# A change to a kernel

A Trainium2 kernel in raw Bass. Each change is traced through the code before it is run; then its result is given, and at the end why.

## The inputs

From the reference program:

~~~python
kernel_name = 'mk_xattn_ffn_d1_seqx_r8_b68cb5'
~~~

The reference program's inputs, by name, type and shape:

~~~text
x: float32 [8, 256, 128]
ctx_1024: float32 [8, 256, 128]
L0_xattn_W_Q: float32 [128, 128]
L0_xattn_W_K: float32 [128, 128]
L0_xattn_W_V: float32 [128, 128]
L0_xattn_W_O: float32 [128, 128]
L0_ffn_Wr: float32 [128, 8]
L0_ffn_br: float32 [8]
L0_ffn_W1: float32 [8, 128, 256]
L0_ffn_b1: float32 [8, 256]
L0_ffn_W2: float32 [8, 256, 128]
L0_ffn_b2: float32 [8, 128]
~~~

## The kernel

This version passes the check below. Parts that the changes do not touch are left out, as marked.

~~~python
from contextlib import ExitStack
import concourse.bass as bass
from concourse import mybir
F32 = mybir.dt.float32
F32R = mybir.dt.float32r
U32 = mybir.dt.uint32
ALU = mybir.AluOpType
ACT = mybir.ActivationFunctionType
AX = mybir.AxisListType
P = 128
EPS = 1e-5
def build(nc, x, ctx_t, w_attn, wr, br, w1, b1_t, w2, b2, out):
    B, S, D = x.shape
    H, DH = 8, D // 8
    E, HID = w1.shape[0], w1.shape[2]
    TT = S // P
    HC = HID // P
    PAIRS = H // 2
    UNITS = TT * TT
# ... lines 20 to 26 stand in the diff
            return stack.enter_context(nc.sbuf_tensor(name, shape, dt))
        def ps(name, shape, dt=F32):
            return stack.enter_context(nc.psum_tensor(name, shape, dt))
        def sem(name):
            return stack.enter_context(nc.semaphore(name))
        ident = sb("ident", [P, P])
# ... lines 33 to 35 left out
        w_qkvo = sb("w_qkvo", [P, 4, D])
# ... lines 37 to 47 left out
        ctxT_in = sb("ctxT_in", [P, S])
        ln1_stats = sb("ln1_stats", [P, TT, 6])
        ln1_mv = sb("ln1_mv", [P, TT, 2])
        ln1_var = sb("ln1_var", [P, TT])
        ln1_rstd = sb("ln1_rstd", [P, TT])
        xn = sb("xn", [P, TT, D])
        xnT = sb("xnT", [P, S])
        q_parts = sb("q_parts", [P, 2, S], F32R)
        k_parts = sb("k_parts", [P, 2, S], F32R)
        k_stack = sb("k_stack", [P, PAIRS, S], F32R)
        q_stack = sb("q_stack", [P, PAIRS, 2, S], F32R)
        v_pad = sb("v_pad", [P, TT, H, 32])
# ... lines 60 to 71 stand in the diff
        x1 = sb("x1", [P, TT, D])
        ln2_stats = sb("ln2_stats", [P, TT, 6])
        ln2_mv = sb("ln2_mv", [P, TT, 2])
        ln2_var = sb("ln2_var", [P, TT])
        ln2_rstd = sb("ln2_rstd", [P, TT])
        x1n = sb("x1n", [P, TT, D])
        x1T_hi = sb("x1T_hi", [P, S], F32R)
        x1T_lo = sb("x1T_lo", [P, S], F32R)
# ... lines 80 to 89 left out
        gate_sum = sb("gate_sum", [P, TT])
        gate_rcp = sb("gate_rcp", [P, TT])
        gates = sb("gates", [P, TT, E])
# ... lines 93 to 106 stand in the diff
            sem("ln1_step"), sem("ln1_var_made"), sem("ln1_rstd_made"), sem("xn_made"))
        xnT_done, xnT_taken = sem("xnT_done"), sem("xnT_taken")
        q_done, q_hi_made, q_lo_made, q_spilled = (
# ... lines 110 to 116 stand in the diff
            sem("sum_step"), sem("sum_made"), sem("log_made"), sem("rcp_made"), sem("attn_made"))
        av_done, heads_taken, wo_done, x1_made = (
            sem("av_done"), sem("heads_taken"), sem("wo_done"), sem("x1_made"))
        ln2_step, ln2_var_made, ln2_rstd_made, x1n_made = (
            sem("ln2_step"), sem("ln2_var_made"), sem("ln2_rstd_made"), sem("x1n_made"))
        x1T_done, x1T_hi_made, x1T_lo_made = sem("x1T_done"), sem("x1T_hi_made"), sem("x1T_lo_made")
# ... lines 123 to 142 stand in the diff
            def load_prepare(b):
                wait(sp, xn_made, b)
                sp.dma_start(x_ln[:], x[b].rearrange("(t p) d -> p t d", p=P)).then_inc(x_ln_in, 16)
                wait(sp, v_done, b)
                sp.dma_start(ctxT_in[:], ctx_t[b]).then_inc(ctx_in, 16)
# ... lines 148 to 188 stand in the diff
            sp.dma_start(wr_sb[:], wr).then_inc(small_in, 16)
            sp.dma_start(br_sb[:], br.unsqueeze(0).to_broadcast([P, E])).then_inc(small_in, 16)
            sp.dma_start(b1_sb[:], b1_t).then_inc(small_in, 16)
# ... lines 192 to 230 stand in the diff
                        score_ps[:, u % 2, 2 * j * P:(2 * j + 2) * P], k_stack[:, j, kt * P:(kt + 1) * P],
                        q_stack[:, j, :, qt * P:(qt + 1) * P], start=(j % 2 == 0), stop=True,
                        skip_group_check=True)
                mm.then_inc(scores_done, 1)
            def subtract_max(b, u):
                pe.wait_ge(max_made, UNITS * b + u + 1)
                m4 = shift_m[:, u % 2, :].unsqueeze(1).to_broadcast([P, BANK // P, P])
# ... lines 238 to 252 stand in the diff
                            h = 2 * g + odd
                            mm = nc.tensor.matmul(misc_ps[32 * g:32 * g + 32, 0:S], v_pad[:, kt, h, :],
# ... lines 255 to 270 stand in the diff
            def route(b):
                pe.wait_ge(x1T_hi_made, b + 1)
                pe.wait_ge(x1T_lo_made, b + 1)
                if isinstance(b, int) and b == 0:
                    pe.wait_ge(wr_hi_made, 1)
                    pe.wait_ge(wr_lo_made, 1)
                for t in range(TT):
                    for n, (xt, w) in enumerate(((x1T_lo, wr_lo), (x1T_lo, wr_hi), (x1T_hi, wr_lo), (x1T_hi, wr_hi))):
# ... lines 279 to 380 stand in the diff
            pe.wait_ge(small_in, 64)
            pipeline(pe, step)
        @block.scalar
        def _(act):
            def take(dst, src, done, b, made):
                act.wait_ge(done, b + 1)
                nc.scalar.activation(dst, src, ACT.Copy).then_inc(made, 1)
            def take_xnT(b):
                wait(act, q_done, b)
                take(xnT[:], misc_ps[:, 0:S], xnT_done, b, xnT_taken)
            def take_q_hi(b):
# ... lines 392 to 416 stand in the diff
            def take_x1T_hi(b):
                wait(act, h_done, E * b)
                take(x1T_hi[:], misc_ps[:, 0:S], x1T_done, b, x1T_hi_made)
# ... lines 420 to 487 stand in the diff
        def _(dve):
            def norm_stats(src, stats, step_sem):
                for t in range(TT):
                    op = nc.vector.bn_stats(stats[:, t, :], src[:, t, :])
                op.then_inc(step_sem, 1)
            def norm_var(b, stats, mv, var, step_sem, var_made):
                for t in range(TT):
                    op = nc.vector.bn_aggr(mv[:, t, :], stats[:, t, :])
                op.then_inc(step_sem, 1)
                dve.wait_ge(step_sem, 2 * b + 2)
                nc.vector.tensor_scalar(var[:], mv[:, :, 1], EPS, None, ALU.add).then_inc(var_made, 1)
            def norm_apply(src, mv, rstd, dst, made):
                for t in range(TT):
                    op = nc.vector.tensor_scalar(dst[:, t, :], src[:, t, :], mv[:, t, 0:1], rstd[:, t:t + 1],
                                                 ALU.subtract, ALU.mult)
                op.then_inc(made, 1)
            def ln1_begin(b):
                dve.wait_ge(x_ln_in, 16 * (b + 1))
                norm_stats(x_ln, ln1_stats, ln1_step)
            def ln1_end(b):
                dve.wait_ge(ln1_rstd_made, b + 1)
                wait(dve, xnT_done, b)
                norm_apply(x_ln, ln1_mv, ln1_rstd, xn, xn_made)
# ... lines 511 to 517 stand in the diff
                norm_stats(x1, ln2_stats, ln2_step)
            def ln2_end(b):
                dve.wait_ge(ln2_rstd_made, b + 1)
                wait(dve, x1T_done, b)
                norm_apply(x1, ln2_mv, ln2_rstd, x1n, x1n_made)
            def low_part(dst, hi, hi_made, b, made):
                dve.wait_ge(hi_made, b + 1)
                nc.vector.tensor_tensor(dst, misc_ps[:, 0:S], hi.bitcast(F32), ALU.subtract).then_inc(made, 1)
            def q_lo(b):
                low_part(q_parts[:, 1, :], q_parts[:, 0, :], q_hi_made, b, q_lo_made)
            def k_lo(b):
                low_part(k_parts[:, 1, :], k_parts[:, 0, :], k_hi_made, b, k_lo_made)
            def x1T_low(b):
                wait(dve, h_done, E * b)
                low_part(x1T_lo[:], x1T_hi[:], x1T_hi_made, b, x1T_lo_made)
            def head_max(b, u):
                dve.wait_ge(scores_done, UNITS * b + u + 1)
                nc.vector.tensor_reduce(shift_m[:, u % 2, :], score_ps[:, u % 2, :].rearrange("p (h q) -> p q h", h=H),
                                        AX.X, ALU.max).then_inc(max_made, 1)
            def normalize(b, u):
                kt, qt = u // TT, u % TT
                dve.wait_ge(rcp_made, UNITS * b + u + 1)
# ... lines 540 to 547 stand in the diff
                nc.vector.tensor_tensor(logits[:], misc_ps[:, 0:TT * E].rearrange("p (t e) -> p t e", e=E),
                                        br_sb[:].unsqueeze(1).to_broadcast([P, TT, E]), ALU.add).then_inc(logits_made, 1)
            def choose_experts(b):
# ... lines 551 to 555 left out
                nc.vector.tensor_tensor(rel[:], logits[:], top8[:, :, 0:1].to_broadcast([P, TT, E]),
# ... lines 557 to 568 left out
                nc.vector.tensor_tensor(chosen[:], first[:], second[:], ALU.add).then_inc(router_step, 1)
            def make_gates(b):
# ... lines 571 to 575 left out
                nc.vector.tensor_reduce(gate_sum[:], chosen_exp[:], AX.X, ALU.add).then_inc(router_step, 1)
                dve.wait_ge(router_step, at + 8)
                nc.vector.reciprocal(gate_rcp[:], gate_sum[:]).then_inc(router_step, 1)
# ... lines 579 to 671 stand in the diff
            nc.vector.tensor_tensor(wr_lo[:], wr_sb[:], wr_hi[:].bitcast(F32), ALU.subtract).then_inc(wr_lo_made, 1)
            dve.wait_ge(w1_in, 16)
            nc.vector.tensor_copy(w1_hi[:], w1_sb[:]).then_inc(w1_hi_made, 1)
            dve.wait_ge(pool_made, 1)
            pipeline(dve, step)
        @block.gpsimd
        def _(pool):
            def rstd(b, var, var_made, dst, made):
                pool.wait_ge(var_made, b + 1)
                nc.gpsimd.tensor_tensor(dst[:], var[:], neg_half[:], ALU.pow).then_inc(made, 1)
            def head_sum(b, u):
                n = UNITS * b + u
                pool.wait_ge(exp_made, n + 1)
                e = e_sb[:, u % 2, :]
                nc.gpsimd.tensor_tensor(half_sum[:], e[:, 0:HQ // 2], e[:, HQ // 2:HQ], ALU.add).then_inc(sum_step, 1)
                pool.wait_ge(sum_step, 2 * n + 1)
# ... lines 688 to 696 stand in the diff
                if prepare:
                    rstd(i + 1, ln1_var, ln1_var_made, ln1_rstd, ln1_rstd_made)
# ... lines 699 to 705 stand in the diff
            nc.gpsimd.affine_select(out=ident[:], in_=ident[:], compare_op=ALU.not_equal, fill=1.0, base=0,
                                    pattern=[[-1, P]], channel_multiplier=1).then_inc(ident_made, 1)
            rstd(0, ln1_var, ln1_var_made, ln1_rstd, ln1_rstd_made)
# ... lines 709 to 713 left out
            pipeline(pool, step)
def kernel(x, ctx_1024, L0_xattn_W_Q, L0_xattn_W_K, L0_xattn_W_V, L0_xattn_W_O, L0_ffn_Wr, L0_ffn_br,
# ... lines 716 to 719 left out
    E, HID = L0_ffn_b1.shape
# ... lines 721 to 743 left out
~~~

## The check

Each version is built for the chip and then run in the instruction-level simulator with its race detector on. The run must end, and the outputs must be finite and agree with the reference within bounds. A version can fail by a data race, a semaphore race, a deadlock, NaN or inf, wrong values, a read of memory that it has not written, or a refusal by the build. The simulator fills memory that was never written with NaN and refuses most reads of bytes that still belong to an earlier tile. The race detector takes semaphore waits and drains, with what follows from them, as order. Queue order serves between TensorE's matmuls and transposes, except in the row-tile case below; on another engine it does not order a compute instruction's write after an earlier compute instruction's read, whatever the distance. It also counts as data races, when nothing orders them, two engines on one PSUM bank and 32-partition quadrant, reads included; two matmuls from different row tiles of one tiling mode into one bank and quadrant; and two Pool instructions in which different Q7 cores both read or both write the same 16 partitions, the cores being counted from each operand's start partition. A wait on an engine's compute instruction covers its earlier compute instructions. Most reads of SBUF or PSUM bytes last written under another tensor's name are refused, padding included.

## Change 1, to the kernel above

~~~diff
--- before.py
+++ after.py
@@ -20,7 +20,6 @@
     HQ = H * P
     BANK = 512
     SCALE = float(DH) ** -0.5
-    STACK_READS = 8
     assert D == P and S == 256 and UNITS == 4
     with ExitStack() as stack:
         def sb(name, shape, dt=F32):
@@ -60,12 +59,12 @@
         q_scratch = nc.dram_tensor("q_scratch", (P, 2, S), F32, kind="Internal").ap()
         k_scratch = nc.dram_tensor("k_scratch", (2, P, 2, S), F32, kind="Internal").ap()
         shift_m = sb("shift_m", [P, 2, P], F32R)
-        e_sb = sb("e_sb", [P, 2, HQ])
+        e_sb = sb("e_sb", [P, UNITS, HQ])
         half_sum = sb("half_sum", [P, HQ // 2])
         quarter_sum = sb("quarter_sum", [P, HQ // 4])
-        e_sum = sb("e_sum", [P, 2, P])
-        log_sum = sb("log_sum", [P, 2, P])
-        e_rcp = sb("e_rcp", [P, 2, P])
+        e_sum = sb("e_sum", [P, UNITS, P])
+        log_sum = sb("log_sum", [P, UNITS, P])
+        e_rcp = sb("e_rcp", [P, UNITS, P])
         attn = sb("attn", [P, TT, H, S])
         headsT = sb("headsT", [P, S])
         x_res = sb("x_res", [P, TT, D])
@@ -93,14 +92,15 @@
         gatesT = sb("gatesT", [E, S])
         hT = sb("hT", [P, 2, HC, S])
         acc = sb("acc", [P, TT, D])
+        y_out = sb("y_out", [P, TT, D])
         score_ps = ps("score_ps", [P, 2, HQ])
-        h_ps = ps("h_ps", [P, 2, HC * S])
-        y_ps = ps("y_ps", [P, BANK])
+        h_ps = ps("h_ps", [P, HC * S])
+        y_ps = ps("y_ps", [P, 2, BANK])
         misc_ps = ps("misc_ps", [P, BANK])
         wq_in, w1_in, w2_in, small_in = sem("wq_in"), sem("w1_in"), sem("w2_in"), sem("small_in")
         x_ln_in, x_res_in, ctx_in = sem("x_ln_in"), sem("x_res_in"), sem("ctx_in")
         zeroed, ident_made, pool_made = sem("zeroed"), sem("ident_made"), sem("pool_made")
-        neg_ident_made, parts_zeroed = sem("neg_ident_made"), sem("parts_zeroed")
+        neg_ident_made, v_zeroed, stacks_free = sem("neg_ident_made"), sem("v_zeroed"), sem("stacks_free")
         w1_hi_made, w1_lo_made, wr_hi_made, wr_lo_made = (
             sem("w1_hi_made"), sem("w1_lo_made"), sem("wr_hi_made"), sem("wr_lo_made"))
         ln1_step, ln1_var_made, ln1_rstd_made, xn_made = (
@@ -110,7 +110,8 @@
             sem("q_done"), sem("q_hi_made"), sem("q_lo_made"), sem("q_spilled"))
         k_done, k_hi_made, k_lo_made, k_spilled = (
             sem("k_done"), sem("k_hi_made"), sem("k_lo_made"), sem("k_spilled"))
-        stacks_in, v_done, v_taken = sem("stacks_in"), sem("v_done"), sem("v_taken")
+        k_spilled2, k_stack_in, q_stack_in = sem("k_spilled2"), sem("k_stack_in"), sem("q_stack_in")
+        v_done, v_taken = sem("v_done"), sem("v_taken")
         scores_done, max_made, shifted, exp_made = (
             sem("scores_done"), sem("max_made"), sem("shifted"), sem("exp_made"))
         sum_step, sum_made, log_made, rcp_made, attn_made = (
@@ -123,20 +124,33 @@
         router_done, logits_made, router_step, rel_made, rel_exp_made, gates_made = (
             sem("router_done"), sem("logits_made"), sem("router_step"), sem("rel_made"),
             sem("rel_exp_made"), sem("gates_made"))
-        gatesT_done, gatesT_taken, b2_done, acc_begun = (
-            sem("gatesT_done"), sem("gatesT_taken"), sem("b2_done"), sem("acc_begun"))
+        gatesT_done, gatesT_taken, b2_done, b2_added = (
+            sem("gatesT_done"), sem("gatesT_taken"), sem("b2_done"), sem("b2_added"))
         h_done, relu_made, y_done, gated, stored = (
             sem("h_done"), sem("relu_made"), sem("y_done"), sem("gated"), sem("stored"))
         ROUTER_STEPS = 9
+        B2_AFTER = 2
         def wait(eng, semaphore, n):
             if not (isinstance(n, int) and n <= 0):
                 eng.wait_ge(semaphore, n)
         def pipeline(eng, step):
-            step(0, True, True, False)
-            with eng.Fori(1, B - 1) as i:
-                step(i, True, True, True)
-            step(B - 1, True, False, True)
-            step(B, False, False, True)
+            step(0, True, True, False, False)
+            step(1, True, True, True, False)
+            with eng.Fori(2, B - 1) as i:
+                step(i, True, True, True, True)
+            step(B - 1, True, False, True, True)
+            step(B, False, False, True, True)
+            step(B + 1, False, False, False, True)
+        OLD = 3
+        SLOTS = E
+        def expert_up_at(slot, new, old):
+            if slot < OLD:
+                return (2, E - OLD + slot) if old else None
+            return (1, slot - OLD) if new else None
+        def expert_down_at(slot, new, old):
+            if slot <= OLD:
+                return (2, E - OLD - 1 + slot) if old else None
+            return (1, slot - OLD - 1) if new else None
         block = stack.enter_context(nc.Block())
         @block.sync
         def _(sp):
@@ -148,41 +162,41 @@
             def load_residual(b):
                 wait(sp, x1_made, b)
                 sp.dma_start(x_res[:], x[b].rearrange("(t p) d -> p t d", p=P)).then_inc(x_res_in, 16)
-            def restack(b):
+            def to_stack(scratch, rows_of, landed):
+                for odd in range(2):
+                    for copy in range(2):
+                        src = scratch(copy).rearrange("(j o d) c s -> o (d c) j s", o=2, d=DH)[odd]
+                        sp.dma_start(rows_of(64 * odd + 32 * copy, odd).bitcast(F32), src).then_inc(landed, 16)
+            def restack_k(b):
+                sp.wait_ge(k_hi_made, b + 1)
+                sp.wait_ge(k_lo_made, b + 1)
+                for part, spilled in enumerate((k_spilled, k_spilled2)):
+                    src = k_parts[:, part, :].bitcast(F32).unsqueeze(1).to_broadcast([P, 2, S])
+                    sp.dma_start(k_scratch[part], src).then_inc(spilled, 16)
+                sp.wait_ge(k_spilled, 16 * (b + 1))
+                sp.wait_ge(k_spilled2, 16 * (b + 1))
+                sp.wait_ge(stacks_free, 16 * (b + 1))
+                to_stack(lambda copy: k_scratch[copy], lambda row, odd: k_stack[row:row + 32, :, :], k_stack_in)
+            def restack_q(b):
                 sp.wait_ge(q_hi_made, b + 1)
                 sp.wait_ge(q_lo_made, b + 1)
                 sp.dma_start(q_scratch, q_parts[:].bitcast(F32)).then_inc(q_spilled, 16)
-                sp.wait_ge(k_hi_made, b + 1)
-                sp.wait_ge(k_lo_made, b + 1)
-                for part in range(2):
-                    src = k_parts[:, part, :].bitcast(F32).unsqueeze(1).to_broadcast([P, 2, S])
-                    sp.dma_start(k_scratch[part], src).then_inc(k_spilled, 16)
-                if isinstance(b, int) and b == 0:
-                    sp.wait_ge(parts_zeroed, 1)
                 sp.wait_ge(q_spilled, 16 * (b + 1))
-                for odd in range(2):
-                    for copy in range(2):
-                        row = 64 * odd + 32 * copy
-                        src = q_scratch.rearrange("(j o d) c s -> o (d c) j s", o=2, d=DH)[odd]
-                        sp.dma_start(q_stack[row:row + 32, :, odd, :].bitcast(F32), src).then_inc(stacks_in, 16)
-                sp.wait_ge(k_spilled, 32 * (b + 1))
-                for odd in range(2):
-                    for copy in range(2):
-                        row = 64 * odd + 32 * copy
-                        src = k_scratch[copy].rearrange("(j o d) c s -> o (d c) j s", o=2, d=DH)[odd]
-                        sp.dma_start(k_stack[row:row + 32, :, :].bitcast(F32), src).then_inc(stacks_in, 16)
+                to_stack(lambda copy: q_scratch, lambda row, odd: q_stack[row:row + 32, :, odd, :], q_stack_in)
             def store(b):
                 sp.wait_ge(gated, E * (b + 1))
-                sp.dma_start(out[b].rearrange("(t p) d -> p t d", p=P), acc[:]).then_inc(stored, 16)
-            def step(i, attend, prepare, experts):
+                sp.dma_start(out[b].rearrange("(t p) d -> p t d", p=P), y_out[:]).then_inc(stored, 16)
+            def step(i, attend, prepare, new, old):
                 if prepare:
                     load_prepare(i + 1)
                 if attend:
                     load_residual(i)
                 if prepare:
-                    restack(i + 1)
-                if experts:
-                    store(i - 1)
+                    restack_k(i + 1)
+                if old:
+                    store(i - 2)
+                if prepare:
+                    restack_q(i + 1)
             sp.dma_start(x_ln[:], x[0].rearrange("(t p) d -> p t d", p=P)).then_inc(x_ln_in, 16)
             sp.dma_start(w_qkvo[:], w_attn).then_inc(wq_in, 16)
             sp.dma_start(ctxT_in[:], ctx_t[0]).then_inc(ctx_in, 16)
@@ -192,39 +206,42 @@
             sp.dma_start(b2_sb[:], b2).then_inc(small_in, 16)
             sp.dma_start(w1_sb[:], w1.rearrange("e d h -> d e h")).then_inc(w1_in, 16)
             sp.dma_start(w2_sb[:], w2.rearrange("e (c p) d -> p (e c) d", p=P)).then_inc(w2_in, 16)
-            restack(0)
+            restack_k(0)
+            restack_q(0)
             pipeline(sp, step)
             sp.wait_ge(stored, 16 * B)
         @block.tensor
         def _(pe):
-            def transpose_xn(b, experts):
+            def transpose_xn(b, new):
                 pe.wait_ge(xn_made, b + 1)
-                if experts:
-                    pe.wait_ge(acc_begun, b - 1)
+                if new:
+                    pe.wait_ge(logits_made, b - 1)
+                else:
+                    pe.wait_ge(k_hi_made, b + 1)
+                    pe.wait_ge(k_lo_made, b + 1)
                 for t in range(TT):
                     mm = nc.tensor.transpose(misc_ps[:, t * P:(t + 1) * P], xn[:, t, :], ident[:])
                 mm.then_inc(xnT_done, 1)
             def project_q(b):
                 pe.wait_ge(xnT_taken, b + 1)
                 nc.tensor.matmul(misc_ps[:, 0:S], w_qkvo[:, 0, :], xnT[:], start=True, stop=True).then_inc(q_done, 1)
-            def project_k(b):
+            def project_k(b, new):
                 pe.wait_ge(ctx_in, 16 * (b + 1))
-                pe.wait_ge(q_hi_made, b + 1)
-                pe.wait_ge(q_lo_made, b + 1)
+                if new:
+                    pe.wait_ge(x1_made, b - 1)
+                elif b > 0:
+                    pe.wait_ge(v_taken, b)
                 nc.tensor.matmul(misc_ps[:, 0:S], w_qkvo[:, 1, :], ctxT_in[:], start=True, stop=True).then_inc(k_done, 1)
             def project_v(b):
-                wait(pe, heads_taken, b)
-                if isinstance(b, int) and b == 0:
-                    pe.wait_ge(k_hi_made, 1)
-                    pe.wait_ge(k_lo_made, 1)
-                for t in range(TT):
-                    mm = nc.tensor.matmul(misc_ps[:, t * P:(t + 1) * P], ctxT_in[:, t * P:(t + 1) * P],
+                for t in range(TT):
+                    mm = nc.tensor.matmul(misc_ps[:, S + t * P:S + (t + 1) * P], ctxT_in[:, t * P:(t + 1) * P],
                                           w_qkvo[:, 2, :], start=True, stop=True)
                 mm.then_inc(v_done, 1)
             def scores(b, u):
                 n, kt, qt = UNITS * b + u, u // TT, u % TT
                 if u == 0:
-                    pe.wait_ge(stacks_in, 16 * STACK_READS * (b + 1))
+                    pe.wait_ge(k_stack_in, 64 * (b + 1))
+                    pe.wait_ge(q_stack_in, 64 * (b + 1))
                 wait(pe, exp_made, n - 1)
                 for j in range(PAIRS):
                     mm = nc.tensor.matmul(
@@ -238,15 +255,19 @@
                 for half in range(2):
                     mm = nc.tensor.matmul(score_ps[:, u % 2, half * BANK:(half + 1) * BANK], neg_ident[:], m4,
                                           start=False, stop=True, skip_group_check=True)
+                    if u == UNITS - 2 and half == 0:
+                        mm.then_inc(stacks_free, 16)
                 mm.then_inc(shifted, 1)
-            def attend_values(b, prepare):
+            def attend_values(b, prepare, new):
+                if new:
+                    pe.wait_ge(b2_added, b)
+                else:
+                    pe.wait_ge(q_hi_made, b + 2)
+                    pe.wait_ge(q_lo_made, b + 2)
+                if prepare:
+                    project_v(b + 1)
                 pe.wait_ge(attn_made, UNITS * (b + 1))
                 pe.wait_ge(v_taken, b + 1)
-                if prepare:
-                    pe.wait_ge(k_hi_made, b + 2)
-                    pe.wait_ge(k_lo_made, b + 2)
-                else:
-                    pe.wait_ge(acc_begun, b)
                 for odd in range(2):
                     for kt in range(TT):
                         for g in range(PAIRS):
@@ -255,16 +276,19 @@
                                                   attn[:, kt, h, :], start=(odd == 0 and kt == 0),
                                                   stop=(odd == 1 and kt == TT - 1))
                 mm.then_inc(av_done, 1)
-            def project_out(b, prepare):
+            def project_out(b, attend):
                 pe.wait_ge(heads_taken, b + 1)
-                if prepare:
+                if attend:
                     pe.wait_ge(v_taken, b + 2)
                 for t in range(TT):
                     mm = nc.tensor.matmul(misc_ps[:, t * P:(t + 1) * P], headsT[:, t * P:(t + 1) * P],
                                           w_qkvo[:, 3, :], start=True, stop=True)
                 mm.then_inc(wo_done, 1)
-            def transpose_x1n(b):
+            def transpose_x1n(b, prepare):
                 pe.wait_ge(x1n_made, b + 1)
+                if prepare:
+                    pe.wait_ge(k_hi_made, b + 3)
+                    pe.wait_ge(k_lo_made, b + 3)
                 for t in range(TT):
                     mm = nc.tensor.transpose(misc_ps[:, t * P:(t + 1) * P], x1n[:, t, :], ident[:])
                 mm.then_inc(x1T_done, 1)
@@ -279,102 +303,96 @@
                         mm = nc.tensor.matmul(misc_ps[:, t * E:(t + 1) * E], xt[:, t * P:(t + 1) * P], w[:],
                                               start=(n == 0), stop=(n == 3))
                 mm.then_inc(router_done, 1)
-            def transpose_gates(b):
+            def transpose_gates(b, prepare):
                 pe.wait_ge(gates_made, b + 1)
-                for t in range(TT):
-                    mm = nc.tensor.transpose(misc_ps[0:E, t * P:(t + 1) * P], gates[:, t, :], ident[:])
+                if prepare:
+                    pe.wait_ge(xnT_taken, b + 3)
+                for t in range(TT):
+                    mm = nc.tensor.transpose(misc_ps[0:E, S + t * P:S + (t + 1) * P], gates[:, t, :], ident[:])
                 mm.then_inc(gatesT_done, 1)
-            def gated_b2(b):
+            def gated_b2(b, prepare):
                 pe.wait_ge(gatesT_taken, b + 1)
+                if prepare:
+                    pe.wait_ge(q_hi_made, b + 3)
+                    pe.wait_ge(q_lo_made, b + 3)
                 for t in range(TT):
                     mm = nc.tensor.matmul(misc_ps[:, t * P:(t + 1) * P], gatesT[:, t * P:(t + 1) * P], b2_sb[:],
                                           start=True, stop=True)
                 mm.then_inc(b2_done, 1)
             def expert_up(b, e):
                 n = E * b + e
+                if e == 0:
+                    pe.wait_ge(x1T_hi_made, b + 1)
+                    pe.wait_ge(x1T_lo_made, b + 1)
                 if e == 0 and isinstance(b, int) and b == 0:
                     pe.wait_ge(w1_hi_made, 1)
                     pe.wait_ge(w1_lo_made, 1)
-                wait(pe, relu_made, n if e == 0 else n - 1)
+                wait(pe, relu_made, n)
                 for c in range(HC):
                     for k, (w, xt) in enumerate(((w1_lo, x1T_hi), (w1_hi, x1T_lo), (w1_hi, x1T_hi))):
-                        mm = nc.tensor.matmul(h_ps[:, e % 2, c * S:(c + 1) * S], w[:, e, c * P:(c + 1) * P], xt[:],
+                        mm = nc.tensor.matmul(h_ps[:, c * S:(c + 1) * S], w[:, e, c * P:(c + 1) * P], xt[:],
                                               start=(k == 0), stop=(k == 2))
                 mm.then_inc(h_done, 1)
             def expert_down(b, e):
                 n = E * b + e
                 pe.wait_ge(relu_made, n + 1)
-                wait(pe, gated, n)
+                wait(pe, gated, n - 1)
                 for t in range(TT):
                     for c in range(HC):
-                        mm = nc.tensor.matmul(y_ps[:, t * D:(t + 1) * D], hT[:, e % 2, c, t * P:(t + 1) * P],
+                        mm = nc.tensor.matmul(y_ps[:, e % 2, t * D:(t + 1) * D], hT[:, e % 2, c, t * P:(t + 1) * P],
                                               w2_sb[:, e * HC + c, :], start=(c == 0), stop=(c == HC - 1))
                 mm.then_inc(y_done, 1)
-            def step(i, attend, prepare, experts):
-                f = i - 1
-                if attend:
-                    scores(i, 0)
-                    scores(i, 1)
-                if experts:
-                    transpose_x1n(f)
-                if attend:
-                    subtract_max(i, 0)
-                if experts:
-                    route(f)
-                    expert_up(f, 0)
-                if attend:
-                    subtract_max(i, 1)
-                if experts:
-                    expert_up(f, 1)
-                if attend:
-                    scores(i, 2)
-                if experts:
-                    transpose_gates(f)
-                    expert_down(f, 0)
-                    expert_up(f, 2)
-                    gated_b2(f)
-                if attend:
-                    subtract_max(i, 2)
-                if experts:
-                    expert_down(f, 1)
-                    expert_up(f, 3)
-                if attend:
-                    scores(i, 3)
-                if prepare:
-                    transpose_xn(i + 1, experts)
-                if experts:
-                    expert_down(f, 2)
-                    expert_up(f, 4)
-                if attend:
-                    subtract_max(i, 3)
-                if prepare:
-                    project_q(i + 1)
-                if experts:
-                    expert_down(f, 3)
-                    expert_up(f, 5)
-                if prepare:
-                    project_k(i + 1)
-                if experts:
-                    expert_down(f, 4)
-                    expert_up(f, 6)
-                    expert_down(f, 5)
-                if attend:
-                    attend_values(i, prepare)
-                if experts:
-                    expert_up(f, 7)
-                if prepare:
-                    project_v(i + 1)
-                if experts:
-                    expert_down(f, 6)
-                if attend:
-                    project_out(i, prepare)
-                if experts:
-                    expert_down(f, 7)
+            def step(i, attend, prepare, new, old):
+                for slot in range(SLOTS):
+                    if up := expert_up_at(slot, new, old):
+                        expert_up(i - up[0], up[1])
+                    if down := expert_down_at(slot, new, old):
+                        expert_down(i - down[0], down[1])
+                    if slot == 0:
+                        if attend:
+                            scores(i, 0)
+                            scores(i, 1)
+                        if new:
+                            project_out(i - 1, attend)
+                    if slot == 1:
+                        if attend:
+                            subtract_max(i, 0)
+                        if prepare:
+                            project_k(i + 1, new)
+                        if attend:
+                            subtract_max(i, 1)
+                    if slot == 2:
+                        if new:
+                            transpose_x1n(i - 1, prepare)
+                        if attend:
+                            scores(i, 2)
+                            scores(i, 3)
+                    if slot == 3:
+                        if new:
+                            route(i - 1)
+                        if attend:
+                            subtract_max(i, 2)
+                    if slot == 4:
+                        if attend:
+                            subtract_max(i, 3)
+                        if prepare:
+                            transpose_xn(i + 1, new)
+                    if slot == 5:
+                        if new:
+                            transpose_gates(i - 1, prepare)
+                        if prepare:
+                            project_q(i + 1)
+                    if slot == 6 and new:
+                        gated_b2(i - 1, prepare)
+                    if slot == 7 and attend:
+                        attend_values(i, prepare, new)
             pe.wait_ge(ident_made, 1)
             pe.wait_ge(wq_in, 16)
+            project_k(0, False)
             transpose_xn(0, False)
             project_q(0)
-            project_k(0)
+            pe.wait_ge(q_hi_made, 1)
+            pe.wait_ge(q_lo_made, 1)
             project_v(0)
             pe.wait_ge(neg_ident_made, 1)
             pe.wait_ge(w2_in, 16)
@@ -392,25 +410,25 @@
                 wait(act, q_spilled, 16 * b)
                 take(q_parts[:, 0, :], misc_ps[:, 0:S], q_done, b, q_hi_made)
             def take_k_hi(b):
-                wait(act, k_spilled, 32 * b)
+                wait(act, k_spilled, 16 * b)
                 take(k_parts[:, 0, :], misc_ps[:, 0:S], k_done, b, k_hi_made)
             def take_v(b):
                 wait(act, av_done, b)
                 if isinstance(b, int) and b == 0:
-                    act.wait_ge(parts_zeroed, 2)
+                    act.wait_ge(v_zeroed, 1)
                 dst = v_pad[:].rearrange("p k (j o) (a d) -> p (k j) (o a) d", o=2, d=DH)[:, :, 0:4:3, :]
-                take(dst, misc_ps[:, 0:S].rearrange("p (n o d) -> p n o d", o=2, d=DH), v_done, b, v_taken)
+                take(dst, misc_ps[:, S:2 * S].rearrange("p (n o d) -> p n o d", o=2, d=DH), v_done, b, v_taken)
             def exponentiate(b, u):
                 n = UNITS * b + u
                 act.wait_ge(shifted, n + 1)
-                wait(act, attn_made, n - 1)
-                nc.scalar.activation(e_sb[:, u % 2, :], score_ps[:, u % 2, :], ACT.Exp, scale=SCALE).then_inc(exp_made, 1)
+                wait(act, attn_made, n - UNITS + 1)
+                nc.scalar.activation(e_sb[:, u, :], score_ps[:, u % 2, :], ACT.Exp, scale=SCALE).then_inc(exp_made, 1)
             def invert_sum(b, u):
                 n = UNITS * b + u
                 act.wait_ge(sum_made, n + 1)
-                nc.scalar.activation(log_sum[:, u % 2, :], e_sum[:, u % 2, :], ACT.Ln).then_inc(log_made, 1)
+                nc.scalar.activation(log_sum[:, u, :], e_sum[:, u, :], ACT.Ln).then_inc(log_made, 1)
                 act.wait_ge(log_made, n + 1)
-                nc.scalar.activation(e_rcp[:, u % 2, :], log_sum[:, u % 2, :], ACT.Exp, scale=-1.0).then_inc(rcp_made, 1)
+                nc.scalar.activation(e_rcp[:, u, :], log_sum[:, u, :], ACT.Exp, scale=-1.0).then_inc(rcp_made, 1)
             def take_heads(b):
                 wait(act, wo_done, b)
                 take(headsT[:], misc_ps[:, 0:S], av_done, b, heads_taken)
@@ -420,68 +438,64 @@
             def router_exp(b):
                 act.wait_ge(rel_made, b + 1)
                 nc.scalar.activation(rel_exp[:], rel[:], ACT.Exp).then_inc(rel_exp_made, 1)
-            def take_gatesT(b):
+            def take_gatesT(b, prepare):
                 wait(act, b2_done, b)
-                take(gatesT[:], misc_ps[0:E, 0:S], gatesT_done, b, gatesT_taken)
+                if prepare:
+                    act.wait_ge(q_done, b + 3)
+                take(gatesT[:], misc_ps[0:E, S:2 * S], gatesT_done, b, gatesT_taken)
             def relu(b, e):
                 n = E * b + e
                 act.wait_ge(h_done, n + 1)
-                wait(act, y_done, n if e == 0 else n - 1)
+                wait(act, y_done, n - 1)
                 for c in range(HC):
-                    op = nc.scalar.activation(hT[:, e % 2, c, :], h_ps[:, e % 2, c * S:(c + 1) * S], ACT.Relu,
+                    op = nc.scalar.activation(hT[:, e % 2, c, :], h_ps[:, c * S:(c + 1) * S], ACT.Relu,
                                               bias=b1_sb[:, e * HC + c:e * HC + c + 1])
                 op.then_inc(relu_made, 1)
-            def step(i, attend, prepare, experts):
-                f = i - 1
-                if experts:
-                    take_x1T_hi(f)
-                if attend:
-                    exponentiate(i, 0)
-                if experts:
-                    relu(f, 0)
-                if attend:
-                    exponentiate(i, 1)
-                if experts:
-                    relu(f, 1)
-                if attend:
-                    invert_sum(i, 0)
-                if experts:
-                    router_exp(f)
-                    take_gatesT(f)
-                    relu(f, 2)
-                if attend:
-                    invert_sum(i, 1)
-                    exponentiate(i, 2)
-                if experts:
-                    relu(f, 3)
-                if prepare:
-                    take_xnT(i + 1)
-                if experts:
-                    relu(f, 4)
-                if attend:
-                    invert_sum(i, 2)
-                    exponentiate(i, 3)
-                if prepare:
-                    take_q_hi(i + 1)
-                if experts:
-                    relu(f, 5)
-                if attend:
-                    invert_sum(i, 3)
-                if prepare:
-                    take_k_hi(i + 1)
-                if experts:
-                    relu(f, 6)
-                if attend:
-                    take_heads(i)
-                if experts:
-                    relu(f, 7)
-                if prepare:
-                    take_v(i + 1)
+            def step(i, attend, prepare, new, old):
+                for slot in range(SLOTS):
+                    if up := expert_up_at(slot, new, old):
+                        relu(i - up[0], up[1])
+                    if slot == 1:
+                        if attend:
+                            exponentiate(i, 0)
+                        if prepare:
+                            take_k_hi(i + 1)
+                    if slot == 2:
+                        if attend:
+                            exponentiate(i, 1)
+                        if new:
+                            take_x1T_hi(i - 1)
+                    if slot == 3 and attend:
+                        invert_sum(i, 0)
+                        exponentiate(i, 2)
+                    if slot == 4:
+                        if attend:
+                            invert_sum(i, 1)
+                        if new:
+                            router_exp(i - 1)
+                        if attend:
+                            exponentiate(i, 3)
+                        if prepare:
+                            take_xnT(i + 1)
+                    if slot == 5:
+                        if prepare:
+                            take_q_hi(i + 1)
+                        if new:
+                            take_gatesT(i - 1, prepare)
+                        if attend:
+                            invert_sum(i, 2)
+                    if slot == 6 and attend:
+                        invert_sum(i, 3)
+                    if slot == 7:
+                        if attend:
+                            take_heads(i)
+                        if prepare:
+                            take_v(i + 1)
             nc.scalar.preload_act_table_set("natural_log_exp_and_others")
             act.wait_ge(small_in, 64)
+            take_k_hi(0)
             take_xnT(0)
             take_q_hi(0)
-            take_k_hi(0)
             take_v(0)
             pipeline(act, step)
         @block.vector
@@ -511,7 +525,7 @@
             def ln2_begin(b):
                 dve.wait_ge(wo_done, b + 1)
                 dve.wait_ge(x_res_in, 16 * (b + 1))
-                wait(dve, acc_begun, b)
+                wait(dve, gated, E * b - E + 1)
                 nc.vector.tensor_tensor(x1[:].rearrange("p t d -> p (t d)"), misc_ps[:, 0:S],
                                         x_res[:].rearrange("p t d -> p (t d)"), ALU.add).then_inc(x1_made, 1)
                 dve.wait_ge(x1_made, b + 1)
@@ -540,8 +554,8 @@
                 if u == 0:
                     wait(dve, av_done, b)
                 nc.vector.tensor_tensor(attn[:, kt, :, qt * P:(qt + 1) * P],
-                                        e_sb[:, u % 2, :].rearrange("p (h q) -> p h q", h=H),
-                                        e_rcp[:, u % 2, :].unsqueeze(1).to_broadcast([P, H, P]),
+                                        e_sb[:, u, :].rearrange("p (h q) -> p h q", h=H),
+                                        e_rcp[:, u, :].unsqueeze(1).to_broadcast([P, H, P]),
                                         ALU.mult).then_inc(attn_made, 1)
             def take_logits(b):
                 dve.wait_ge(router_done, b + 1)
@@ -579,93 +593,98 @@
                 dve.wait_ge(router_step, at + 9)
                 nc.vector.tensor_tensor(gates[:], chosen_exp[:], gate_rcp[:].unsqueeze(2).to_broadcast([P, TT, E]),
                                         ALU.mult).then_inc(gates_made, 1)
-            def begin_acc(b):
-                dve.wait_ge(b2_done, b + 1)
-                wait(dve, stored, 16 * b)
-                nc.vector.tensor_tensor(acc[:].rearrange("p t d -> p (t d)"), misc_ps[:, 0:S],
-                                        x1[:].rearrange("p t d -> p (t d)"), ALU.add).then_inc(acc_begun, 1)
             def add_expert(b, e):
                 n = E * b + e
                 dve.wait_ge(y_done, n + 1)
+                wait(dve, gated, n)
                 if e == 0:
-                    dve.wait_ge(acc_begun, b + 1)
-                wait(dve, gated, n)
-                for t in range(TT):
-                    op = nc.vector.scalar_tensor_tensor(out=acc[:, t, :], in0=y_ps[:, t * D:(t + 1) * D],
-                                                        scalar=gates[:, t, e:e + 1], in1=acc[:, t, :],
+                    dve.wait_ge(gates_made, b + 1)
+                if e == B2_AFTER + 1:
+                    dve.wait_ge(b2_added, b + 1)
+                if e == E - 1:
+                    wait(dve, stored, 16 * b)
+                src = x1 if e == 0 else acc
+                dst = y_out if e == E - 1 else acc
+                for t in range(TT):
+                    op = nc.vector.scalar_tensor_tensor(out=dst[:, t, :], in0=y_ps[:, e % 2, t * D:(t + 1) * D],
+                                                        scalar=gates[:, t, e:e + 1], in1=src[:, t, :],
                                                         op0=ALU.mult, op1=ALU.add)
                 op.then_inc(gated, 1)
-            def step(i, attend, prepare, experts):
-                f = i - 1
+            def add_b2(b):
+                dve.wait_ge(b2_done, b + 1)
+                dve.wait_ge(gated, E * b + B2_AFTER + 1)
+                nc.vector.tensor_tensor(acc[:].rearrange("p t d -> p (t d)"), misc_ps[:, 0:S],
+                                        acc[:].rearrange("p t d -> p (t d)"), ALU.add).then_inc(b2_added, 1)
+            def step(i, attend, prepare, new, old):
+                f, g = i - 1, i - 2
                 if attend:
                     head_max(i, 0)
-                if experts:
+                if new:
+                    ln2_begin(f)
+                    dve.wait_ge(ln2_step, 2 * f + 1)
+                if attend:
+                    head_max(i, 1)
+                if new:
+                    norm_var(f, ln2_stats, ln2_mv, ln2_var, ln2_step, ln2_var_made)
+                if old:
+                    add_expert(g, 4)
+                if prepare:
+                    k_lo(i + 1)
+                if old:
+                    add_expert(g, 5)
+                if new:
+                    ln2_end(f)
+                if attend:
+                    head_max(i, 2)
+                if new:
                     x1T_low(f)
-                if experts:
+                if old:
+                    add_expert(g, 6)
+                if attend:
+                    head_max(i, 3)
+                    normalize(i, 0)
+                if prepare:
+                    ln1_begin(i + 1)
+                    dve.wait_ge(ln1_step, 2 * i + 3)
+                if new:
                     take_logits(f)
                     dve.wait_ge(logits_made, f + 1)
-                if attend:
-                    head_max(i, 1)
-                if experts:
+                if old:
+                    add_expert(g, 7)
+                if prepare:
+                    norm_var(i + 1, ln1_stats, ln1_mv, ln1_var, ln1_step, ln1_var_made)
+                if new:
                     choose_experts(f)
                 if attend:
-                    normalize(i, 0)
-                if experts:
+                    normalize(i, 1)
+                if new:
                     make_gates(f)
-                if attend:
-                    head_max(i, 2)
-                if experts:
-                    begin_acc(f)
-                if prepare:
-                    ln1_begin(i + 1)
-                    dve.wait_ge(ln1_step, 2 * i + 3)
-                if experts:
+                if prepare:
+                    ln1_end(i + 1)
+                if new:
                     add_expert(f, 0)
                 if prepare:
-                    norm_var(i + 1, ln1_stats, ln1_mv, ln1_var, ln1_step, ln1_var_made)
-                if attend:
-                    normalize(i, 1)
-                if experts:
+                    q_lo(i + 1)
+                if attend:
+                    normalize(i, 2)
+                if new:
                     add_expert(f, 1)
-                if attend:
-                    head_max(i, 3)
-                if prepare:
-                    ln1_end(i + 1)
-                if experts:
                     add_expert(f, 2)
-                if attend:
-                    normalize(i, 2)
-                if experts:
+                    add_b2(f)
+                if attend:
+                    normalize(i, 3)
+                if new:
                     add_expert(f, 3)
-                if prepare:
-                    q_lo(i + 1)
-                if experts:
-                    add_expert(f, 4)
-                if attend:
-                    normalize(i, 3)
-                if prepare:
-                    k_lo(i + 1)
-                if experts:
-                    add_expert(f, 5)
-                    add_expert(f, 6)
-                if attend:
-                    ln2_begin(i)
-                    dve.wait_ge(ln2_step, 2 * i + 1)
-                if experts:
-                    add_expert(f, 7)
-                if attend:
-                    norm_var(i, ln2_stats, ln2_mv, ln2_var, ln2_step, ln2_var_made)
-                    ln2_end(i)
             ln1_begin(0)
             dve.wait_ge(ln1_step, 1)
             norm_var(0, ln1_stats, ln1_mv, ln1_var, ln1_step, ln1_var_made)
-            nc.vector.memset(q_stack[:].bitcast(F32), 0.0).then_inc(parts_zeroed, 1)
-            nc.vector.memset(v_pad[:], 0.0).then_inc(parts_zeroed, 1)
+            nc.vector.memset(q_stack[:].bitcast(F32), 0.0).then_inc(stacks_free, 16)
+            nc.vector.memset(v_pad[:], 0.0).then_inc(v_zeroed, 1)
             ln1_end(0)
             dve.wait_ge(ident_made, 1)
             nc.vector.tensor_scalar(neg_ident[:], ident[:], -1.0, None, ALU.mult).then_inc(neg_ident_made, 1)
+            k_lo(0)
             q_lo(0)
-            k_lo(0)
             dve.wait_ge(small_in, 64)
             nc.vector.tensor_copy(wr_hi[:], wr_sb[:]).then_inc(wr_hi_made, 1)
             dve.wait_ge(wr_hi_made, 1)
@@ -688,9 +707,11 @@
                 nc.gpsimd.tensor_tensor(quarter_sum[:], half_sum[:, 0:HQ // 4], half_sum[:, HQ // 4:HQ // 2],
                                         ALU.add).then_inc(sum_step, 1)
                 pool.wait_ge(sum_step, 2 * n + 2)
-                nc.gpsimd.tensor_tensor(e_sum[:, u % 2, :], quarter_sum[:, 0:P], quarter_sum[:, P:2 * P],
+                nc.gpsimd.tensor_tensor(e_sum[:, u, :], quarter_sum[:, 0:P], quarter_sum[:, P:2 * P],
                                         ALU.add).then_inc(sum_made, 1)
-            def step(i, attend, prepare, experts):
+            def step(i, attend, prepare, new, old):
+                if new:
+                    rstd(i - 1, ln2_var, ln2_var_made, ln2_rstd, ln2_rstd_made)
                 if attend:
                     head_sum(i, 0)
                     head_sum(i, 1)
@@ -699,7 +720,6 @@
                 if attend:
                     head_sum(i, 2)
                     head_sum(i, 3)
-                    rstd(i, ln2_var, ln2_var_made, ln2_rstd, ln2_rstd_made)
             nc.gpsimd.memset(neg_half[:], -0.5).then_inc(zeroed, 1)
             nc.gpsimd.memset(ident[:], 0.0).then_inc(zeroed, 1)
             pool.wait_ge(zeroed, 2)
~~~

### Trace

1. Hunks in order.
   - STACK_READS goes.
   - e_sb, e_sum, log_sum and e_rcp grow from 2 to UNITS = 4 slots.
   - y_out is new; h_ps loses its second slot; y_ps gains one.
   - parts_zeroed becomes v_zeroed and stacks_free; stacks_in becomes k_stack_in and q_stack_in; k_spilled2 is new; acc_begun becomes b2_added.
   - The pipeline deepens to batches i+1, i, i-1, i-2, with slot helpers.
   - SP splits restack and delays store to i-2.
   - PE is reordered and misc_ps is split into [0:S] and [S:2S].
   - ACT, DVE and Pool steps are reordered to match; begin_acc becomes add_b2.

2. PSUM space. score_ps is 2*1024*4 = 8 KiB, which is 4 banks. The old version had score 4, y 1 and misc 1, so h_ps had at most 2 banks for 2*HC*256 fp32, and HC is at most 2. The new version has 4 + 1 + 2 + 1 = 8 banks, so it fits. SBUF grows by about 8 KiB for e_sb, 3 KiB for the sums and 1 KiB for y_out, which is small.

3. stacks_free: can DVE's and PE's increments stand in for one another? The memset of q_stack gives 16. `sp.wait_ge(stacks_free, 16 * (b + 1))` at b=0 needs it. PE's first increment comes in subtract_max(0,2), after scores(0,0), which waits k_stack_in 64 and so follows SP's wait. The increments are ordered. For b=1 the value 32 comes from the first matmul of subtract_max(0,2), issued after scores(0,3) in slot 2, and matmuls complete in program order, so both stacks have been read.

4. Spills. k_lo(b) overwrites k_parts[:,1], which the k_spilled2 DMA read. SP waits k_spilled2 before the stack reads, PE waits k_stack_in before project_k(b), and k_hi_made follows. The same chain orders the k_scratch rewrite. q_scratch is covered by q_stack_in in scores. Closed.

5. Single h_ps and double y_ps. expert_up n waits `relu_made, n`, so the bank has been read. expert_down n waits `gated, n - 1`, which frees y slot e % 2 from n-2. relu n waits y_done n-1, which frees hT slot n-2. Each pairs correctly at n = 0, 1, 8.

6. DVE reuse. ln2_begin(f) waits gated >= 8f-7, past add_expert(f-1,0), the last reader of x1. make_gates(f) rewrites gates after add_expert(f-1,7); the router_step waits on later DVE instructions cover that read. add_expert(f,0) writes acc under `wait(dve, gated, n)`. y_out waits stored 16*b before e=7. These hold.

7. Deadlock, middle trip i=2. PE slot 0 has up(0,5), down(0,4), scores(2,0), scores(2,1) and project_out(1), which waits heads_taken 2 and v_taken 3 from ACT's slot 7 of i=1. DVE runs head_max(2,0) and ln2_begin(1), giving x1_made 2, which project_k(3) needs. k_lo(3) and ln2_end(1) feed transpose_x1n(1). scores(2,3) needs exp(2,1), which ACT runs before take_x1T_hi. take_logits(1) feeds transpose_xn(3) in slot 4; down(1,0) in slot 4 feeds add_expert(1,0). b2_added 2 is met before attend_values(2). No cycle appears. In the last steps the optional waits vanish with their producers.

8. misc_ps is one bank: S + S = 512 fp32. Each handover must therefore be ordered across both halves.
   - project_out to project_k: x1_made >= i.
   - project_k to transpose_x1n: k_hi_made and k_lo_made >= i+2.
   - transpose_x1n to route: x1T_hi_made and x1T_lo_made.
   - route to transpose_xn: logits_made >= i.
   - transpose_xn to transpose_gates: xnT_taken >= i+2.

9. Next come transpose_gates(i-1) into [0:E, S:2S] and project_q(i+1) into [0:S], with no reader between. ACT then runs `take_q_hi(i + 1)` and `take_gatesT(i - 1, prepare)`. Can take_gatesT overlap PE's q matmul? `act.wait_ge(q_done, b + 3)` with b=i-1 requires i+2, so the q matmul has finished. That side is closed.

10. Can take_gatesT overlap DVE's read of the same bank? DVE's q_lo(i+1) reads `misc_ps[:, 0:S]` on all 128 partitions, waiting only `dve.wait_ge(hi_made, b + 1)`, that is q_hi_made >= i+2. ACT's take_gatesT reads `misc_ps[0:E, S:2*S]` in quadrant 0 and waits b2_done i-1, q_done i+2 and gatesT_done i. At i=1 these are b2_done none (b=0), q_done 3 and gatesT_done 1; q_lo waits q_hi_made 3. Once take_q_hi(2) ends, both are free to start.

11. Search for an edge between them. From DVE to ACT: take_gatesT would need a semaphore incremented by q_lo or something later. q_lo_made is awaited only by SP's restack_q and PE's gated_b2 and attend_values, all later than project_q; q_done and gatesT_done precede q_lo. From ACT to DVE: gatesT_taken is awaited only by gated_b2. q_lo comes after add_expert(f,0), which waits y_done, gated and gates_made; the awaited y_done comes from expert_down(f,0) in slot 4. None depends on gatesT_taken. normalize(i,2) does wait rcp_made from invert_sum(i,2), after take_gatesT on ACT, but it comes after q_lo on DVE. No order exists either way.

12. The Trainium skill's PSUM page says that a ScalarE read and a VectorE read on one bank and quadrant collide even at disjoint columns, and that guarding must be by bank and quadrant. The check counts reads too. Partitions 0:8 and 0:128 share quadrant 0, so this is a violation in step(1) and every later preparing step.

13. Remaining misc_ps uses. gated_b2 waits gatesT_taken and q_hi/q_lo. project_v follows b2_added. ACT reads v only after take_heads, whose av_done is after both PE writes, and the next project_out waits v_taken. In the prologue, k, xn, q and v are chained by waits, and project_k(1) waits v_taken 1. In step 0, attend_values waits q_hi_made and q_lo_made 2. These hold.

14. Weighing. Buffer rotations, stack handover and liveness hold. The unordered pair of take_gatesT on ACT and q_lo on DVE in the misc_ps bank is missing an edge on every schedule, first at i=1. Values would probably stay right in a simulator, so the race detector should be what reports it. The forecast is a data race through a PSUM bank conflict.

Verdict before the run: it fails with a data race (chance of passing: 6 in 100).

### Result

The version failed with a data race.

~~~text
PsumBankConflict: PSUM bank conflict (core 0): DVE READ(misc_ps) and the earlier Activation READ(misc_ps) both use PSUM bank 7, partitions 0-31, and nothing orders them: the earlier instruction is Activation instruction #41 and engine DVE is only synchronized with Activation instructions through #40.
Prior Instruction I-1142 : ACT Activation wait:S[gatesT_done]>=1 out=[dt.float32@gatesT_set:[[256, 8], [1, 256]]] in=[dt.float32@misc_ps_set+256:[[512, 8], [1, 256]], 0, 1, 0] func=ActivationFunctionType.Copy  update:S[gatesT_taken]++1
Current Instruction I-1564 : DVE TensorTensor wait:S[q_hi_made]>=3 out=[dt.float32r@q_parts_set+256:[[512, 128], [1, 256]]] in=[dt.float32@misc_ps_set:[[512, 128], [1, 256]], dt.float32@q_parts_set:[[512, 128], [1, 256]]] op=AluOpType.subtract  update:S[q_lo_made]++1
~~~

## Trying a fix

Steps 10 to 12 found this: I-1142 is `take_gatesT(0, True)` and I-1564 is `q_lo(2)`, reading bank 7 on partitions 0-31 in `step(1)`. A repair must order them; replacing the `q_done` wait by `q_lo_made` does, since `q_lo` follows the q matmul through `q_hi_made`.

~~~diff
--- before.py
+++ after.py
@@ -442,5 +442,5 @@
                 wait(act, b2_done, b)
                 if prepare:
-                    act.wait_ge(q_done, b + 3)
+                    act.wait_ge(q_lo_made, b + 3)
                 take(gatesT[:], misc_ps[0:E, S:2 * S], gatesT_done, b, gatesT_taken)
             def relu(b, e):
~~~

`q_lo_made` at b + 3 puts the VectorE read and the q matmul before the ScalarE read. The risk is a deadlock, but `q_lo(i + 1)` needs only `take_q_hi(i + 1)`, `invert_sum(i, 1)` and `relu(f, 0)` from ScalarE, all issued earlier; `normalize(i, 2)` comes later. `gated_b2` already waits for both events. Space and counts stay unchanged. A second hidden conflict remains possible, though the other printed handovers appear ordered. Chance of passing: 88 in 100.

The patched version gave wrong values.

~~~text
output 0 (8, 256, 128): relative error 2.801e-02 (under 2e-2 is asked for); farthest at (5, 248, 26): 0.3349796235561371 for 0.8068616986274719
~~~

### A second try, on top of the first

The first cause was right and its patch held: the bank conflict is gone, and a fault that it hid now shows. The message gives relative error 2.801e-02 against a bound of 2e-2, and no race. Change 1 gave `e_sb` UNITS = 4 slots; `exponentiate` writes and `normalize` reads `e_sb[:, u, :]`, but `head_sum` on Pool, a line outside the diff, still takes `e = e_sb[:, u % 2, :]`. For units 2 and 3 it sums slots 0 and 1, so those units are divided by the head sums of units 0 and 1. Those slots are written and ordered, hence no NaN and no race. The line that set this off is the new index in `exponentiate`. The repair must make the sum read slot `u`; going back to two slots would undo the change's deeper buffering.

~~~diff
--- before.py
+++ after.py
@@ -702,5 +702,5 @@
                 n = UNITS * b + u
                 pool.wait_ge(exp_made, n + 1)
-                e = e_sb[:, u % 2, :]
+                e = e_sb[:, u, :]
                 nc.gpsimd.tensor_tensor(half_sum[:], e[:, 0:HQ // 2], e[:, HQ // 2:HQ], ALU.add).then_inc(sum_step, 1)
                 pool.wait_ge(sum_step, 2 * n + 1)
~~~

`exp_made` at n + 1 already covers the write of slot `u`. Its next writer, four units later, waits `attn_made` at n + 1, which follows this sum through `sum_made`, `log_made` and `rcp_made`. So the new read is ordered on both sides, with no new wait and no deadlock. The remaining `u % 2` indices address `score_ps` and `shift_m`, which still have two slots. What is left is a further value fault in lines not printed. Chance of passing: 95 in 100.

The patched version passed the check.

The run confirms both one-line edits together; it was not run on a chip, and the `e_sb` edit was not tested alone. Both cure real faults. The wait gives up the overlap of `take_gatesT` and `q_lo`, and holds later ScalarE work behind it. A `gatesT_taken` wait in front of `q_lo` is another place (not run). In the first forecast, "needs only" is false: earlier `take_k_hi`, `take_x1T_hi` and `take_xnT` are needed too, and so, likely, is `router_exp`, whose reader stands in lines left out.

## Why change 1 failed

The rule that decides the race is that two engines may not touch one PSUM bank and 32-partition quadrant unordered, reads included. The check states it, and the Trainium skill's PSUM page measures it for ScalarE and VectorE reads, disjoint columns included: error 1004 and mostly wrong data. A chip can meet this collision whenever the two reads overlap in time (not run).

Before the change, `pe.wait_ge(acc_begun, b - 1)` held `transpose_xn` until the gates and b2 results had left the bank.

The second fault falls under another rule: producer and readers of a slotted buffer must use one index. Before the change, `u % 2` stood in `exponentiate`, `head_sum` and `normalize` alike. Semaphores order accesses but do not choose the slot, so a read of an older, ordered slot is no race and shows only in the values.

The trace in hindsight. The forecast of the first failure was right, and steps 10 to 12 decided it.

Step 14 is false in two places. "Buffer rotations" do not all hold, and "Values would probably stay right" fails: with the race gone, the run gave relative error 2.801e-02. No step compared Pool's read of `e_sb` with the new index, although step 1 lists the growth to 4 slots. In step 11, "awaited only by" leaves out PE's wait for `q_lo_made` at 1 before `project_v(0)`; it counts only `q_lo(0)` and gives no order to the pair.

The results settle that the detector counts this read pair. The patched version ran to its end, so no deadlock of the kind that step 7 looks for appeared with the added wait in place.

To carry over. When a change packs a second result into another part of a PSUM bank, check that semaphores order every two accesses, reads or writes, that different engines make to the bank in one 32-partition quadrant, because disjoint columns do not separate them. When a buffer gains slots, check the index in every writer and reader, including those the diff does not touch.
